# A change to a kernel

A Trainium2 kernel in raw Bass. Each change is traced through the code before it is run; then its result is given, and at the end why.

## The inputs

From the reference program:

~~~python
kernel_name = 'mk_perceiver_d1_seqx_r4_1ae3d5'
~~~

The reference program's inputs, by name, type and shape:

~~~text
x: float32 [2, 64, 256]
ctx_1024: float32 [2, 1024, 256]
L0_xattn_Wq: float32 [256, 1024]
L0_xattn_Wkv: float32 [256, 2048]
L0_xattn_null_key: float32 [64]
L0_xattn_null_value: float32 [64]
L0_xattn_Wout: float32 [1024, 256]
L0_xattn_bout: float32 [256]
L0_attn_Wq: float32 [256, 256]
L0_attn_Wk: float32 [256, 256]
L0_attn_Wv: float32 [256, 512]
L0_attn_Wg: float32 [256, 512]
L0_attn_Wgk1: float32 [256, 16]
L0_attn_Wgk2: float32 [16, 256]
L0_attn_bgk2: float32 [256]
L0_attn_Wo: float32 [512, 256]
L0_attn_g_norm_weight: float32 [128]
L0_ffn_wg: float32 [256, 8]
L0_ffn_fc1_w: float32 [8, 1024, 256]
L0_ffn_fc1_b: float32 [8, 1024]
L0_ffn_fc2_w: float32 [8, 1024, 256]
L0_ffn_fc2_b: float32 [8, 256]
L0_ffn_ln_gamma: float32 [256]
L0_ffn_ln_beta: float32 [256]
~~~

## The kernel

This version passes the check below. Parts that the changes do not touch are left out, as marked.

~~~python
from contextlib import ExitStack
import numpy as np
import concourse.bass as bass
from concourse import mybir
F32 = mybir.dt.float32
F32R = mybir.dt.float32r
BF16 = mybir.dt.bfloat16
U32 = mybir.dt.uint32
ALU = mybir.AluOpType
ACT = mybir.ActivationFunctionType
AX = mybir.AxisListType
P = 128
B, S, D = 2, 64, 256
# ... lines 14 to 16 left out
DC = D // P
CK = 256
# ... lines 19 to 24 left out
PK = PG // KT
LH, LDK, LDV, LR = 4, 64, 128, 16
LEVELS = [32, 16, 8, 4, 2, 1]
NL = len(LEVELS)
GATE_NORM = 16.0
E, FH = 8, 1024
FC = FH // P
N_TOK = B * S
CAP = 2 * int(1.25 * ((N_TOK + E - 1) // E))
SLOTS = 64
# ... lines 35 to 41 stand in the diff
    t = np.arange(P)
    c[:, C_EYE:C_EYE + P] = np.eye(P)
# ... lines 44 to 49 stand in the diff
        cols = t[right]
        same = block[:, None] == block[None, cols]
        c[:, C_MASK + n * 64:C_MASK + (n + 1) * 64] = same & ~right[:, None]
        u, at = t[:, None], t[None, :]
        in_right = (u >= edge[None, :]) & (u <= at)
        in_left = (u > at) & (u < edge[None, :])
        c[:, C_DECAY + n * P:C_DECAY + (n + 1) * P] = np.where(right[None, :], in_right, in_left)
    c[:, C_SLOT:] = np.arange(1, E * SLOTS + 1)
    return c
def block_kernel(nc, a, out):
    with ExitStack() as whole:
        def sem(name):
            return whole.enter_context(nc.semaphore(name))
        def alloc(stack, name, shape, dt=F32):
            return stack.enter_context(nc.sbuf_tensor(name, shape, dt))
        ps = whole.enter_context(nc.psum_tensor("ps", [P, 8, 512], F32))
        def keep(name, shape, dt=F32):
            return alloc(whole, name, shape, dt)
        const = keep("const", [P, C_WIDTH])
        eye = const[:, C_EYE:C_EYE + P]
# ... lines 70 to 75 stand in the diff
        x0 = keep("x0", [P, D])
        x1 = keep("x1", [P, D])
        x2 = keep("x2", [P, D])
        xn = keep("xn", [P, D])
        xnT = keep("xnT", [P, DC, P])
        bout = keep("bout", [P, D])
        gamma = keep("gamma", [P, D])
        beta = keep("beta", [P, D])
        gnorm = keep("gnorm", [P, LDV])
        stat = keep("stat", [P, 4, 16])
        w_lq = keep("w_lq", [P, DC, LH * LDK])
        w_lk = keep("w_lk", [P, DC, LH * LDK])
        w_lv = keep("w_lv", [P, DC, LH * LDV])
        w_lg = keep("w_lg", [P, DC, LH * LDV])
        w_lo = keep("w_lo", [P, LH, D])
        w_gk1 = keep("w_gk1", [P, DC, LR])
        w_gk2 = keep("w_gk2", [32, LH * LDK])
        w_route = keep("w_route", [P, DC, E])
        b1 = keep("b1", [P, E, FC])
        b2 = keep("b2", [P, E // 2, D])
# ... lines 96 to 117 left out
        w_out = alloc(attn_b, "w_out", [P, FC, D])
# ... lines 119 to 123 left out
        mixedT = alloc(attn_b, "mixedT", [P, FC, P])
# ... lines 125 to 127 left out
        w1, w2 = [], []
# ... lines 129 to 133 left out
        lkT = alloc(lin, "lkT", [P, 2, P])
        lowT = alloc(lin, "lowT", [32, P])
        gate = alloc(lin, "gate", [P, 4, LH * LDK])
        lv = alloc(lin, "lv", [P, LH * LDV])
        silu = alloc(lin, "silu", [P, 2, LH * LDV])
        decay = alloc(lin, "decay", [P, 2, NL, P])
        kx = alloc(lin, "kx", [P, 2, NL, P])
        qx = alloc(lin, "qx", [P, 2, NL, 2, 64])
        att = alloc(lin, "att", [P, LH, P])
        lo = alloc(lin, "lo", [P, 3, LH * LDV])
        loT = decay[:, 0, 0:LH]
# ... lines 145 to 155 stand in the diff
        hu = alloc(moe, "hu", [P, FC, 2, CAP])
# ... lines 157 to 163 stand in the diff
        null_sums = sem("null_sums")
        half_ready = sem("half_ready")
        warmer_ready = sem("warmer_ready")
# ... lines 167 to 175 left out
        ld_exp = [sem(f"ld_exp{e}") for e in range(E)]
        st_out = sem("st_out")
# ... lines 178 to 181 left out
        xn_ready = sem("xn_ready")
# ... lines 183 to 204 left out
        mixT_ready = sem("mixT_ready")
        mixT_half = sem("mixT_half")
        den_psum = sem("den_psum")
# ... lines 208 to 213 stand in the diff
        logit_psum = sem("logit_psum")
        qk_psum = sem("qk_psum")
        qk_ready = sem("qk_ready")
        v_psum = sem("v_psum")
        v_ready = sem("v_ready")
        g_psum = sem("g_psum")
        gln_ready = sem("gln_ready")
        g_ready = sem("g_ready")
        dec_psum = sem("dec_psum")
# ... lines 223 to 228 stand in the diff
        lo_psum = sem("lo_psum")
        sq_ready = sem("sq_ready")
        ms_ready = sem("ms_ready")
        lr_ready = sem("lr_ready")
        lo_ready = sem("lo_ready")
        loT_psum = sem("loT_psum")
        loT_ready = sem("loT_ready")
# ... lines 236 to 243 stand in the diff
        xd_psum = sem("xd_psum")
        xd_ready = sem("xd_ready")
        gated_ready = sem("gated_ready")
# ... lines 247 to 255 left out
        y_ready = sem("y_ready")
        c_psum = sem("c_psum")
# ... lines 258 to 260 left out
        STEPS = NU * KT
        AHEAD = KT + 1
# ... lines 263 to 268 stand in the diff
            return (5, 7)[g]
        block = whole.enter_context(nc.Block())
        @block.sync
        def _(sp):
            def load_ctxT(n):
                if n >= 2:
                    sp.wait_ge(ctxT_ready, n - 1)
                cols = slice(n * CK, (n + 1) * CK)
                sp.dma_start(stage_t[:, n % 2], a["ctxT"][:, cols].rearrange("(c p) n -> p c n", p=P)).then_inc(ld_ctxT[n], 16)
            def load_ctx(n):
                if n >= 2:
                    sp.wait_ge(ctx_ready, n - 1)
                rows = slice(n * CK, (n + 1) * CK)
                sp.dma_start(stage_n[:, n % 2], a["ctx"][rows].rearrange("(t p) d -> p t d", p=P)).then_inc(ld_ctx[n], 16)
# ... lines 283 to 290 left out
            sp.dma_start(x0[:], a["x"]).then_inc(ld_x, 16)
            sp.dma_start(const[:, 0:C_STRICT], a["const"][:, 0:C_STRICT]).then_inc(ld_eye, 16)
# ... lines 293 to 308 left out
            for e in range(E):
                half = SLOTS * (e % 2)
                sp.dma_start(b2[half:half + SLOTS, e // 2, :],
                             a["b2"][e:e + 1, :].broadcast_to([SLOTS, D])).then_inc(ld_small, 16)
            sp.dma_start(w_v[:], a["Wkv"][:, INNER:2 * INNER].rearrange("(c p) n -> p c n", p=P)).then_inc(ld_wv, 16)
            sp.dma_start(w_out[:], chunked("Wout")).then_inc(ld_wv, 16)
            load_ctxT(2)
            load_ctx(2)
            sp.dma_start(w_lq[:], chunked("lWq")).then_inc(ld_lin, 16)
            sp.dma_start(w_lk[:], chunked("lWk")).then_inc(ld_lin, 16)
            sp.dma_start(w_lv[:], chunked("lWv")).then_inc(ld_lin, 16)
            sp.dma_start(w_lg[:], chunked("lWg")).then_inc(ld_lin, 16)
            sp.dma_start(w_lo[:], chunked("lWo")).then_inc(ld_lin, 16)
            sp.dma_start(w_gk1[:], chunked("Wgk1")).then_inc(ld_lin, 16)
            sp.dma_start(w_gk2[0:LR + 1], a["Wgk2b"]).then_inc(ld_lin, 16)
            sp.dma_start(w_route[:], chunked("wg")).then_inc(ld_lin, 16)
# ... lines 325 to 327 left out
            for e in range(E):
                if e == 0:
                    sp.wait_ge(ctx_ready, B * NC)
                if e == 1:
                    sp.wait_ge(k_psum, STEPS)
                if e == 2:
                    sp.wait_ge(mix_done, STEPS)
                    sp.wait_ge(esum_ready, STEPS)
                if e == 7:
                    sp.wait_ge(wo_psum, 1)
# ... lines 338 to 344 stand in the diff
            nc.gpsimd.memset(warmer[:], 0.5).then_inc(warmer_ready, 1)
            nc.gpsimd.memset(minus_half[:], -0.5).then_inc(half_ready, 1)
            pool.wait_ge(half_ready, 1)
            for n in range(3):
                pool.wait_ge(var_ready, n + 1)
                nc.gpsimd.tensor_tensor(stat[:, n, 9:10], stat[:, n, 8:9], minus_half[:, 0:1], ALU.pow).then_inc(rstd_ready, 1)
                if n == 0:
# ... lines 352 to 356 left out
                    pool.wait_ge(ld_eye, 16)
                    nc.gpsimd.tensor_tensor(ex_sum[0:H].rearrange("p h b q -> p h (b q)"),
                                            null_ex[0:H].unsqueeze(1).broadcast_to([H, H, P]),
                                            eye[0:H, 0:H].unsqueeze(2).broadcast_to([H, H, P]),
                                            ALU.mult).then_inc(null_sums, 1)
# ... lines 362 to 368 stand in the diff
                    nc.gpsimd.memset(hT[:], 0.0).then_inc(zero_ready, 1)
            pool.wait_ge(var_ready, 4)
            nc.gpsimd.tensor_tensor(stat[:, 3, 9:10], stat[:, 3, 8:9], minus_half[:, 0:1], ALU.pow).then_inc(rstd_ready, 1)
        @block.scalar
        def _(act):
            seq = [0]
            def link(ins):
                seq[0] += 1
                ins.then_inc(act_seq, 1)
                act.wait_ge(act_seq, seq[0])
            def copy(dst, src, done):
                nc.scalar.activation(dst, src, ACT.Copy).then_inc(done, 1)
# ... lines 381 to 384 left out
            def keys_tanh(kp):
# ... lines 386 to 389 left out
                src = ps[:, K_BANK + kp % 2].rearrange("p (j n) -> p j n", j=PK)
                nc.scalar.activation(keys[:, u % 2, PK * i:PK * (i + 1)], src, ACT.Tanh).then_inc(k_ready, 1)
# ... lines 392 to 397 left out
            for j in range(2):
                act.wait_ge(q_psum, j + 1)
                src = ps[:, 1 + j].rearrange("p (j t) -> p j t", t=P)
                nc.scalar.activation(qT[:, 4 * j:4 * j + 4], src, ACT.Tanh).then_inc(q_tanh, 1)
# ... lines 402 to 406 left out
            nc.scalar.activation(null_ex[0:H], ps[0:H, 3, 0:P], ACT.Exp, scale=DH ** -0.5).then_inc(null_ready, 1)
            for s in range(STEPS):
# ... lines 409 to 414 left out
                nc.scalar.activation(ex_h[:, r], ps[:, S_BANK + s % 2], ACT.Exp, scale=DH ** -0.5).then_inc(e_ready, 1)
                if s + AHEAD < STEPS:
                    keys_tanh(s + AHEAD)
            act.preload_act_table_set("natural_log_exp_and_others")
            for g in range(G):
                act.wait_ge(mix_done, STEPS - (G - 1 - g) * KT)
                copy(mixT[:, 1, HG * g:HG * (g + 1), B - 1, :],
                     ps[:, mix_bank(1, g)].rearrange("p (h q) -> p h q", q=S), mixT_half)
            act.wait_ge(xnT_psum, 2)
            copy(xnT[:], ps[:, 0, 0:DC * P].rearrange("p (c t) -> p c t", c=DC), xnT_ready)
            act.wait_ge(logit_psum, 1)
# ... lines 426 to 458 stand in the diff
                        act.wait_ge(hT_ready, 2 * (n - 1) + half + 1)
                    nc.scalar.activation(ht[:, 4 * half:4 * half + 4], hu[:, 4 * half:4 * half + 4], ACT.Tanh,
                                         scale=0.5).then_inc(ht_ready, 1)
                if n == 0:
                    act.wait_ge(gatedT_psum, 1)
                    copy(gatedT[:], ps[:, 3].rearrange("p (n t) -> p n t", t=P), gatedT_ready)
        @block.vector
        def _(dve):
            V = nc.vector
            seq = [0]
            def link(ins):
                seq[0] += 1
                ins.then_inc(dve_seq, 1)
                dve.wait_ge(dve_seq, seq[0])
            def norm_stats(n, src):
                link(V.bn_stats(stat[:, n, 0:6], src))
                link(V.bn_aggr(stat[:, n, 6:8], stat[:, n, 0:6]))
                V.tensor_scalar(stat[:, n, 8:9], stat[:, n, 7:8], LN_EPS, None, ALU.add).then_inc(var_ready, 1)
            def normalise(n, dst, src):
                dve.wait_ge(rstd_ready, n + 1)
                return V.tensor_scalar(dst, src, stat[:, n, 6:7], stat[:, n, 9:10], ALU.subtract, ALU.mult)
            def low_part(dst, full, high):
                return V.tensor_tensor(dst, full, high.bitcast(F32), ALU.subtract)
# ... lines 482 to 527 left out
            for s in range(STEPS):
# ... lines 529 to 534 left out
                low_part(ex_l[:, r], ex[:, r], ex_h[:, r]).then_inc(el_ready, 1)
# ... lines 536 to 541 left out
                V.tensor_tensor(total, total, tile, ALU.add).then_inc(esum_ready, 1)
# ... lines 543 to 549 left out
            def finish_group(g):
                dve.wait_ge(den_psum, g + 1)
                link(V.reciprocal(share[:, g], ps[:, den_bank(g)].rearrange("p (j t) -> p j t", t=P)))
                dve.wait_ge(o_psum, g + 1)
                V.tensor_tensor(mixedT[:, PG * g:PG * (g + 1)], ps[:, value_bank(g)].rearrange("p (j t) -> p j t", t=P),
                                share[:, g], ALU.mult).then_inc(o_ready, 1)
            evacuate(NU - 2, 1)
# ... lines 557 to 572 stand in the diff
                rows = slice(64 * r, 64 * r + 64)
# ... lines 574 to 596 stand in the diff
                mask = const[:, C_MASK + 64 * n:C_MASK + 64 * n + 64].bitcast(U32).rearrange("p (m l) -> p m l", l=half)
                mask = mask.unsqueeze(1).broadcast_to([P, LH, 64 // half, half])
                dst = att[:].rearrange("p h (m w l) -> p h m w l", w=2, l=half)[:, :, :, 1, :]
                ins = V.copy_predicated(dst, mask, src)
                if n + 1 < NL:
# ... lines 602 to 665 stand in the diff
                    chunks = slice(4 * half, 4 * half + 4)
                    dve.wait_ge(hidT_psum, 2 * n + half + 1)
                    if n >= 1:
                        dve.wait_ge(hT_ready, 2 * (n - 1) + half + 1)
                    bias = b1[:, 2 * n:2 * n + 2, chunks].rearrange("p e c -> p c e").unsqueeze(3)
                    V.tensor_tensor(hu[:, chunks],
                                    ps[:, 6 + half].rearrange("p (c e s) -> p c e s", c=4, e=2)[:, :, :, 0:CAP],
                                    bias.broadcast_to([P, 4, 2, CAP]), ALU.add).then_inc(hu_ready, 1)
                for half in range(2):
# ... lines 675 to 678 left out
                    V.scalar_tensor_tensor(out=hT[:, n % 2, chunks, :, 0:CAP], in0=ht[:, chunks], scalar=1.0,
                                           in1=hu[:, chunks], op0=ALU.add, op1=ALU.mult).then_inc(hT_ready, 1)
            def rows_out(n):
# ... lines 682 to 690 stand in the diff
            bias_and_silu(2)
            bias_and_silu(3)
# ... lines 693 to 705 stand in the diff
            MM = nc.tensor.matmul
            def warm(n, bank):
                for _ in range(n):
                    MM(ps[:, bank], warmer[:, 0:P], warmer[:], start=True, stop=True)
            def transpose_xn(n):
                pe.wait_ge(xn_ready, n + 1)
# ... lines 712 to 719 left out
            def project_keys(kp):
# ... lines 721 to 727 left out
                for j in range(PK):
                    cols = slice((PK * i + j) * P, (PK * i + j + 1) * P)
# ... lines 730 to 770 left out
            def values(g):
                pe.wait_ge(mixT_ready, 2 * DC + g + 1)
                pe.wait_ge(mixT_half, g + 1)
                pe.wait_ge(ld_wv, 32)
                for j in range(PG):
                    for half in range(DC):
                        for r in range(2):
                            h = HG * g + 2 * j + r
                            last = MM(ps[64 * r:64 * r + 64, value_bank(g), j * P:(j + 1) * P],
                                      w_v[:, half, h * DH:(h + 1) * DH],
                                      mixT[:, half, h].rearrange("p b q -> p (b q)"), start=False,
# ... lines 782 to 793 stand in the diff
            warm(6, 7)
            project_keys(0)
# ... lines 796 to 828 left out
            denominators(1)
            null_values(1)
# ... lines 831 to 905 stand in the diff
                for half in range(2):
                    if n:
                        pe.wait_ge(hid_ready, 2 * (n - 1) + half + 1)
                    for c in range(DC):
                        for j in range(2):
                            e = 2 * n + j
                            last = MM(ps[SLOTS * j:SLOTS * (j + 1), half], xd[:, c, e * SLOTS:(e + 1) * SLOTS],
                                      w1[e][:, c, half * 512:(half + 1) * 512], start=c == 0, stop=c == DC - 1)
                    last.then_inc(f1_psum, 1)
            def turn(n):
                for half in range(2):
# ... lines 917 to 919 left out
                    for c in range(4):
                        last = nc.tensor.transpose(ps[:, 6 + half, c * P:(c + 1) * P],
                                                   hid[:, (4 * half + c) * P:(4 * half + c + 1) * P], eye)
# ... lines 923 to 947 stand in the diff
            combine(0)
# ... lines 949 to 959 stand in the diff
    "lWq": "L0_attn_Wq", "lWk": "L0_attn_Wk", "lWv": "L0_attn_Wv", "lWg": "L0_attn_Wg", "lWo": "L0_attn_Wo",
    "Wgk1": "L0_attn_Wgk1", "gnorm": "L0_attn_g_norm_weight", "wg": "L0_ffn_wg", "fc2": "L0_ffn_fc2_w",
    "b2": "L0_ffn_fc2_b", "gamma": "L0_ffn_ln_gamma", "beta": "L0_ffn_ln_beta",
# ... lines 963 to 991 left out
~~~

## The check

Each version is built for the chip and then run in the instruction-level simulator with its race detector on. The run must end, and the outputs must be finite and agree with the reference within bounds. A version can fail by a data race, a semaphore race, a deadlock, NaN or inf, wrong values, a read of memory that it has not written, or a refusal by the build. The simulator fills memory that was never written with NaN and refuses most reads of bytes that still belong to an earlier tile.

## Change 1, to the kernel above

~~~diff
--- before.py
+++ after.py
@@ -35,7 +35,7 @@
 LN_EPS = 1e-5
 GATE_EPS = 1.1920929e-07
 assert B * S == P and CAP <= SLOTS
-C_EYE, C_ONES, C_STRICT, C_IOTA8, C_MASK, C_DECAY, C_SLOT = 0, 128, 256, 384, 392, 776, 1544
+C_EYE, C_ONES, C_STRICT, C_IOTA8, C_FIRST, C_MASK, C_DECAY, C_SLOT = 0, 128, 256, 384, 392, 400, 784, 1552
 C_WIDTH = C_SLOT + E * SLOTS
 def shape_constants():
     c = np.zeros((P, C_WIDTH), np.float32)
@@ -44,6 +44,7 @@
     c[:, C_STRICT:C_STRICT + P] = t[:, None] < t[None, :]
     c[:, C_ONES:C_ONES + P] = 1.0
     c[:, C_IOTA8:C_IOTA8 + E] = np.arange(E)
+    c[:, C_FIRST:C_FIRST + E] = np.arange(E) * SLOTS + 1
     for n, half in enumerate(LEVELS):
         block, right = t // (2 * half), t // half % 2 == 1
         edge = block * 2 * half + half
@@ -70,6 +71,7 @@
         strict = const[:, C_STRICT:C_STRICT + P]
         ones = const[:, C_ONES:C_ONES + P]
         iota8 = const[:, C_IOTA8:C_IOTA8 + E]
+        first_slot = const[:, C_FIRST:C_FIRST + E]
         slot_no = const[:, C_SLOT:C_SLOT + E * SLOTS]
         minus_half = keep("minus_half", [P, LH])
         warmer = keep("warmer", [P, 512], BF16)
@@ -145,11 +147,23 @@
         lstat = alloc(lin, "lstat", [P, 4, LH])
         lin.close()
         moe = whole
-        rt = alloc(moe, "rt", [P, 16, 8])
-        rt_idx = alloc(moe, "rt_idx", [P, 8], U32)
-        pick = alloc(moe, "pick", [P, 2, E])
-        onehot = alloc(moe, "onehot", [P, E * SLOTS])
-        gated = alloc(moe, "gated", [P, E * SLOTS])
+        top = alloc(moe, "top", [P, E])
+        top_idx = alloc(moe, "top_idx", [P, E], U32)
+        below = alloc(moe, "below", [P, E])
+        top_exp = alloc(moe, "top_exp", [P, E])
+        gate_sum = alloc(moe, "gate_sum", [P, 4])
+        gates = alloc(moe, "gates", [P, 2])
+        pick = alloc(moe, "pick", [P, 2, E], BF16)
+        kept = alloc(moe, "kept", [P, 2, E])
+        place = alloc(moe, "place", [P, 2, E])
+        picked = alloc(moe, "picked", [P, 2, E])
+        slot = alloc(moe, "slot", [P, 2])
+        strict_b = alloc(moe, "strict_b", [P, P], BF16)
+        ones_b = alloc(moe, "ones_b", [P, P], BF16)
+        xn_h = alloc(moe, "xn_h", [P, D], F32R)
+        xn_l = alloc(moe, "xn_l", [P, D], F32R)
+        onehot = alloc(moe, "onehot", [P, E * SLOTS], F32R)
+        gated = alloc(moe, "gated", [P, 2, E * SLOTS])
         gatedT = alloc(moe, "gatedT", [P, E // 2, P])
         xd = alloc(moe, "xd", [P, DC, E * SLOTS])
         hid = alloc(moe, "hid", [P, FH])
@@ -157,7 +171,7 @@
         ht = alloc(moe, "ht", [P, FC, 2, CAP])
         hT = alloc(moe, "hT", [P, 2, FC, 2, SLOTS])
         ysb = alloc(moe, "ysb", [P, 2, D])
-        fin = alloc(moe, "fin", [P, 3, D])
+        fin = alloc(moe, "fin", [P, 2, D])
         ld_x = sem("ld_x")
         ld_eye = sem("ld_eye")
         ld_const = sem("ld_const")
@@ -208,6 +222,7 @@
         o_psum = sem("o_psum")
         o_ready = sem("o_ready")
         wo_psum = sem("wo_psum")
+        x0_ready = sem("x0_ready")
         x1_ready = sem("x1_ready")
         low_psum = sem("low_psum")
         low_ready = sem("low_ready")
@@ -223,6 +238,9 @@
         dec_ready = sem("dec_ready")
         gtanh_ready = sem("gtanh_ready")
         kx_ready = sem("kx_ready")
+        kx_pool = sem("kx_pool")
+        gain_ready = sem("gain_ready")
+        own_ready = sem("own_ready")
         qx_ready = sem("qx_ready")
         lev_psum = sem("lev_psum")
         att_ready = sem("att_ready")
@@ -236,8 +254,10 @@
         lw_psum = sem("lw_psum")
         x2_ready = sem("x2_ready")
         rl_psum = sem("rl_psum")
-        rd_ready = sem("rd_ready")
-        rexp_ready = sem("rexp_ready")
+        below_ready = sem("below_ready")
+        top_exp_ready = sem("top_exp_ready")
+        triangle_ready = sem("triangle_ready")
+        xn_split = sem("xn_split")
         pick_ready = sem("pick_ready")
         loc_psum = sem("loc_psum")
         oh_ready = sem("oh_ready")
@@ -263,6 +283,7 @@
         def mix_bank(half, g):
             return 2 * half + g
         K_BANK, S_BANK = 4, 6
+        Y_BANK = (2, 5)
         def den_bank(g):
             return (4, 6)[g]
         def value_bank(g):
@@ -338,7 +359,7 @@
                 sp.dma_start(w1[e][:], a["fc1T"][e].rearrange("(c p) n -> p c n", p=P)).then_inc(ld_exp[e], 16)
                 sp.dma_start(w2[e][:], a["fc2"][e].rearrange("(c p) n -> p c n", p=P)).then_inc(ld_exp[e], 16)
             sp.wait_ge(out_ready, 1)
-            sp.dma_start(out, fin[:, 2, :]).then_inc(st_out, 16)
+            sp.dma_start(out, fin[:, 1, :]).then_inc(st_out, 16)
             sp.wait_ge(st_out, 16)
         @block.gpsimd
         def _(pool):
@@ -362,7 +383,21 @@
                     pool.wait_ge(wo_psum, 1)
                     nc.gpsimd.memset(lowT[:], 1.0).then_inc(zero_ready, 1)
                     nc.gpsimd.memset(lqT[:], 0.0).then_inc(zero_ready, 1)
+                    pool.wait_ge(ld_const, 16)
+                    nc.gpsimd.tensor_copy(strict_b[:], strict).then_inc(triangle_ready, 1)
+                    nc.gpsimd.tensor_copy(ones_b[:], ones).then_inc(triangle_ready, 1)
                 if n == 1:
+                    pool.wait_ge(dec_ready, 3)
+                    pool.wait_ge(qk_ready, 3)
+                    for pair in range(2):
+                        nc.gpsimd.tensor_tensor(kx[:, pair, 4:NL], decay[:, pair, 4:NL],
+                                                lkT[:, pair].unsqueeze(1).broadcast_to([P, NL - 4, P]),
+                                                ALU.mult).then_inc(kx_pool, 1)
+                    pool.wait_ge(v_ready, 2)
+                    nc.gpsimd.tensor_tensor(lo[:, 1].rearrange("p (h d) -> p h d", d=LDV),
+                                            silu[:, 1].rearrange("p (h d) -> p h d", d=LDV),
+                                            gnorm[:].unsqueeze(1).broadcast_to([P, LH, LDV]),
+                                            ALU.mult).then_inc(gain_ready, 1)
                     pool.wait_ge(ms_ready, 1)
                     nc.gpsimd.tensor_tensor(lstat[:, 2], lstat[:, 1], minus_half[:], ALU.pow).then_inc(lr_ready, 1)
                 if n == 2:
@@ -426,33 +461,40 @@
             link(nc.scalar.activation(gate[:, 0], ps[:, 3, 0:D], ACT.Abs))
             link(nc.scalar.activation(gate[:, 1], gate[:, 0], ACT.Exp, scale=-1.0))
             nc.scalar.activation(gate[:, 2], gate[:, 1], ACT.Ln, bias=1.0).then_inc(gln_ready, 1)
-            act.preload_act_table_set("exp_and_others")
             act.wait_ge(v_psum, 1)
             copy(lv[:], ps[:, 4], v_ready)
             for pair in range(2):
                 act.wait_ge(dec_psum, pair + 1)
-                bank = (6, 2)[pair]
-                src = ps[:, bank:bank + 2, :].rearrange("p a n -> p (a n)")[:, 0:NL * P]
-                nc.scalar.activation(decay[:, pair].rearrange("p l t -> p (l t)"), src, ACT.Exp,
+                nc.scalar.activation(decay[:, pair, 0:4], ps[:, 6 + pair].rearrange("p (l t) -> p l t", t=P), ACT.Exp,
                                      scale=1.0 / GATE_NORM).then_inc(dec_ready, 1)
+            act.wait_ge(dec_psum, 3)
+            nc.scalar.activation(decay[:, :, 4:NL], ps[:, 2].rearrange("p (j l t) -> p j l t", j=2, t=P), ACT.Exp,
+                                 scale=1.0 / GATE_NORM).then_inc(dec_ready, 1)
+            act.preload_act_table_set("exp_and_others")
             act.wait_ge(g_psum, 1)
             nc.scalar.activation(silu[:, 0], ps[:, 5], ACT.Tanh, scale=0.5).then_inc(gtanh_ready, 1)
             act.wait_ge(lo_psum, 1)
-            nc.scalar.activation(lo[:, 0], ps[:, 2], ACT.Square).then_inc(sq_ready, 1)
-            act.wait_ge(loT_psum, 1)
-            copy(loT[:], ps[:, 3].rearrange("p (c t) -> p c t", t=P), loT_ready)
+            for h in range(2):
+                nc.scalar.activation(lo[:, 0, h * LDV:(h + 1) * LDV], ps[:, 2, h * LDV:(h + 1) * LDV], ACT.Square,
+                                     accum_out=lstat[:, 0, h:h + 1]).then_inc(sq_ready, 1)
+            for half in range(2):
+                act.wait_ge(loT_psum, half + 1)
+                copy(loT[:, 2 * half:2 * half + 2], ps[:, 6 + half, 0:2 * P].rearrange("p (c t) -> p c t", t=P), loT_ready)
             act.wait_ge(xnT_psum, 3)
             copy(xnT[:], ps[:, 0, 0:DC * P].rearrange("p (c t) -> p c t", c=DC), xnT_ready)
-            act.wait_ge(rd_ready, 1)
-            nc.scalar.activation(rt[:, 2], rt[:, 1], ACT.Exp, accum_out=rt[:, 3, 0:1]).then_inc(rexp_ready, 1)
-            act.wait_ge(xd_psum, 2)
-            copy(xd[:, 1], ps[:, 5], xd_ready)
+            act.wait_ge(below_ready, 1)
+            nc.scalar.activation(top_exp[:], below[:], ACT.Exp, accum_out=gate_sum[:, 0:1]).then_inc(top_exp_ready, 1)
+            act.wait_ge(xd_psum, 1)
+            copy(xd[:, :, 0:P], ps[:, 6, 0:DC * P].rearrange("p (c n) -> p c n", c=DC), xd_ready)
             for n in range(E // 2):
                 for half in range(2):
                     act.wait_ge(f1_psum, 2 * n + half + 1)
                     if n >= 1:
                         act.wait_ge(hidT_psum, 2 * (n - 1) + half + 1)
                     copy(hid[:, half * 512:(half + 1) * 512], ps[:, half], hid_ready)
+                    if n == 0 and half == 0:
+                        act.wait_ge(xd_psum, 3)
+                        copy(xd[:, 1, P:], ps[:, 5, 0:E * SLOTS - P], xd_ready)
                 for half in range(2):
                     act.wait_ge(hu_ready, 2 * n + half + 1)
                     if n >= 1:
@@ -557,16 +599,15 @@
             finish_group(0)
             evacuate(NU - 1, 1)
             dve.wait_ge(ld_small, 16 * (5 + E))
-            V.tensor_tensor(x1[:], x0[:], bout[:], ALU.add).then_inc(x1_ready, 1)
+            V.tensor_tensor(x0[:], x0[:], bout[:], ALU.add).then_inc(x0_ready, 1)
             finish_group(1)
             dve.wait_ge(wo_psum, 1)
-            dve.wait_ge(x1_ready, 1)
-            link(V.tensor_tensor(x1[:], x1[:], ps[:, 2, 0:D], ALU.add))
-            norm_stats(1, x1[:])
-            normalise(1, xn[:], x1[:]).then_inc(xn_ready, 1)
+            norm_stats(1, ps[:, 2, 0:D])
+            normalise(1, xn[:], ps[:, 2, 0:D]).then_inc(xn_ready, 1)
+            V.tensor_copy(x1[:], ps[:, 2, 0:D]).then_inc(x1_ready, 1)
             dve.wait_ge(low_psum, 1)
             dve.wait_ge(zero_ready, 5)
-            V.tensor_copy(lowT[0:LR], ps[0:LR, 2, 0:P]).then_inc(low_ready, 1)
+            V.tensor_copy(lowT[0:LR], ps[0:LR, 3, 0:P]).then_inc(low_ready, 1)
             dve.wait_ge(qk_psum, 1)
             qk = ps[:, 1].rearrange("p (w j t) -> p w j t", w=2, j=2)
             for r in range(2):
@@ -574,23 +615,32 @@
                 V.tensor_scalar(lqT[rows, :, r, :], qk[rows, 0], LDK ** -0.5, None, ALU.mult).then_inc(qk_ready, 1)
             V.tensor_copy(lkT[:], qk[:, 1]).then_inc(qk_ready, 1)
             dve.wait_ge(gln_ready, 1)
-            V.scalar_tensor_tensor(out=gate[:, 3], in0=ps[:, 3, 0:D], scalar=0.0, in1=gate[:, 2], op0=ALU.min,
+            V.scalar_tensor_tensor(out=gate[:, 3], in0=ps[:, 3, D:2 * D], scalar=0.0, in1=gate[:, 2], op0=ALU.min,
                                    op1=ALU.subtract).then_inc(g_ready, 1)
+            dve.wait_ge(lev_psum, 1)
+            V.tensor_tensor(att[:], ps[:, 0].rearrange("p (h t) -> p h t", t=P),
+                            eye.unsqueeze(1).broadcast_to([P, LH, P]), ALU.mult).then_inc(own_ready, 1)
             dve.wait_ge(qk_ready, 3)
-            for pair in range(2):
-                dve.wait_ge(dec_ready, pair + 1)
-                V.tensor_tensor(kx[:, pair], decay[:, pair],
-                                lkT[:, pair].unsqueeze(1).broadcast_to([P, NL, P]), ALU.mult).then_inc(kx_ready, 1)
-                for n, half in enumerate(LEVELS):
+            def decayed_queries(pair, levels):
+                for n in levels:
+                    half = LEVELS[n]
                     right = lqT[:, pair].rearrange("p r (m w l) -> p r m w l", w=2, l=half)[:, :, :, 1, :]
                     dec = decay[:, pair, n].rearrange("p (m w l) -> p m w l", w=2, l=half)[:, :, 1, :]
                     dec = dec.unsqueeze(1).broadcast_to([P, 2, 64 // half, half])
                     V.tensor_tensor(qx[:, pair, n].rearrange("p r (m l) -> p r m l", l=half), right, dec,
                                     ALU.mult).then_inc(qx_ready, 1)
-            dve.wait_ge(ld_const, 16)
-            dve.wait_ge(lev_psum, 1)
-            link(V.tensor_tensor(att[:], ps[:, 0].rearrange("p (h t) -> p h t", t=P),
-                                 eye.unsqueeze(1).broadcast_to([P, LH, P]), ALU.mult))
+            for pair in range(2):
+                dve.wait_ge(dec_ready, pair + 1)
+                V.tensor_tensor(kx[:, pair, 0:4], decay[:, pair, 0:4],
+                                lkT[:, pair].unsqueeze(1).broadcast_to([P, 4, P]), ALU.mult).then_inc(kx_ready, 1)
+                decayed_queries(pair, range(4))
+            dve.wait_ge(dec_ready, 3)
+            for pair in range(2):
+                decayed_queries(pair, range(4, NL))
+            dve.wait_ge(gtanh_ready, 1)
+            V.scalar_tensor_tensor(out=silu[:, 1], in0=silu[:, 0], scalar=1.0, in1=ps[:, 5], op0=ALU.add,
+                                   op1=ALU.mult).then_inc(v_ready, 1)
+            dve.wait_ge(own_ready, 1)
             for n, half in enumerate(LEVELS):
                 dve.wait_ge(lev_psum, 2 + n // 2)
                 src = ps[:, (1, 6, 7)[n // 2], 256 * (n % 2):256 * (n % 2) + 256].rearrange("p (h m l) -> p h m l", h=LH, l=half)
@@ -602,64 +652,64 @@
                     link(ins)
                 else:
                     ins.then_inc(att_ready, 1)
-            dve.wait_ge(gtanh_ready, 1)
-            link(V.scalar_tensor_tensor(out=silu[:, 1], in0=silu[:, 0], scalar=1.0, in1=ps[:, 5], op0=ALU.add,
-                                        op1=ALU.mult))
-            V.scalar_tensor_tensor(out=lo[:, 1].rearrange("p (h d) -> p h d", d=LDV),
-                                   in0=silu[:, 1].rearrange("p (h d) -> p h d", d=LDV), scalar=0.5,
-                                   in1=gnorm[:].unsqueeze(1).broadcast_to([P, LH, LDV]), op0=ALU.mult,
-                                   op1=ALU.mult).then_inc(v_ready, 1)
-            dve.wait_ge(sq_ready, 1)
-            link(V.tensor_reduce(lstat[:, 0], lo[:, 0].rearrange("p (h d) -> p h d", d=LDV), AX.X, ALU.add))
-            V.tensor_scalar(lstat[:, 1], lstat[:, 0], 1.0 / LDV, LN_EPS, ALU.mult, ALU.add).then_inc(ms_ready, 1)
+            dve.wait_ge(lo_psum, 2)
+            for h in range(2, LH):
+                mine = ps[:, 3, (h - 2) * LDV:(h - 1) * LDV]
+                V.scalar_tensor_tensor(out=lo[:, 0, h * LDV:(h + 1) * LDV], in0=mine, scalar=1.0, in1=mine,
+                                       op0=ALU.mult, op1=ALU.mult, accum_out=lstat[:, 0, h:h + 1]).then_inc(sq_ready, 1)
+            dve.wait_ge(sq_ready, 4)
+            V.tensor_scalar(lstat[:, 1], lstat[:, 0], 4.0 / LDV, 4.0 * LN_EPS, ALU.mult, ALU.add).then_inc(ms_ready, 1)
             dve.wait_ge(lr_ready, 1)
-            link(V.tensor_tensor(lo[:, 2].rearrange("p (h d) -> p h d", d=LDV),
-                                 ps[:, 2].rearrange("p (h d) -> p h d", d=LDV),
-                                 lstat[:, 2].unsqueeze(2).broadcast_to([P, LH, LDV]), ALU.mult))
-            dve.wait_ge(v_ready, 2)
-            V.tensor_tensor(lo[:, 0], lo[:, 2], lo[:, 1], ALU.mult).then_inc(lo_ready, 1)
+            dve.wait_ge(gain_ready, 1)
+            for h in range(LH):
+                V.scalar_tensor_tensor(out=lo[:, 2, h * LDV:(h + 1) * LDV],
+                                       in0=ps[:, 2 + h // 2, (h % 2) * LDV:(h % 2 + 1) * LDV],
+                                       scalar=lstat[:, 2, h:h + 1], in1=lo[:, 1, h * LDV:(h + 1) * LDV],
+                                       op0=ALU.mult, op1=ALU.mult).then_inc(lo_ready, 1)
             dve.wait_ge(lw_psum, 1)
-            link(V.tensor_tensor(x2[:], x1[:], ps[:, 4, 0:D], ALU.add))
-            norm_stats(2, x2[:])
-            normalise(2, xn[:], x2[:]).then_inc(xn_ready, 1)
-            V.tensor_tensor(x2[:], x2[:], beta[:], ALU.add).then_inc(x2_ready, 1)
+            norm_stats(2, ps[:, 4, 0:D])
+            normalise(2, xn[:], ps[:, 4, 0:D]).then_inc(xn_ready, 1)
+            V.tensor_tensor(x2[:], ps[:, 4, 0:D], beta[:], ALU.add).then_inc(x2_ready, 1)
+            dve.wait_ge(xn_ready, 3)
+            link(V.tensor_copy(xn_h[:], xn[:]))
+            low_part(xn_l[:], xn[:], xn_h[:]).then_inc(xn_split, 1)
             dve.wait_ge(rl_psum, 1)
             logits = ps[:, 1, 0:E]
-            link(V.max(rt[:, 0], logits))
-            link(V.max_index(rt_idx[:], rt[:, 0], logits))
-            V.tensor_scalar(rt[:, 1], rt[:, 0], rt[:, 0, 0:1], None, ALU.subtract).then_inc(rd_ready, 1)
-            idx = rt[:, 4, 0:2]
-            link(V.tensor_copy(idx, rt_idx[:, 0:2]))
+            link(V.max(top[:], logits))
+            link(V.max_index(top_idx[:], top[:], logits))
+            V.tensor_tensor(pick[:], iota8.unsqueeze(1).broadcast_to([P, 2, E]),
+                            top_idx[:, 0:2].unsqueeze(2).broadcast_to([P, 2, E]), ALU.is_equal).then_inc(pick_ready, 1)
+            V.tensor_scalar(below[:], top[:], top[:, 0:1], None, ALU.subtract).then_inc(below_ready, 1)
+            dve.wait_ge(top_exp_ready, 1)
+            link(V.tensor_reduce(gate_sum[:, 1:2], top_exp[:, 0:2], AX.X, ALU.add))
+            link(V.scalar_tensor_tensor(out=gate_sum[:, 2:3], in0=gate_sum[:, 0:1], scalar=GATE_EPS,
+                                        in1=gate_sum[:, 1:2], op0=ALU.mult, op1=ALU.max))
+            link(V.reciprocal(gate_sum[:, 3:4], gate_sum[:, 2:3]))
+            link(V.tensor_scalar(gates[:], top_exp[:, 0:2], gate_sum[:, 3:4], None, ALU.mult))
+            dve.wait_ge(loc_psum, 1)
+            places = ps[:, 2, 0:2 * E].rearrange("p (k e) -> p k e", k=2)
+            V.tensor_tensor(place[:], places, first_slot.unsqueeze(1).broadcast_to([P, 2, E]),
+                            ALU.add)
+            link(V.scalar_tensor_tensor(out=kept[:], in0=places, scalar=float(CAP), in1=pick[:], op0=ALU.is_lt,
+                                        op1=ALU.mult))
             for k in range(2):
-                V.tensor_scalar(pick[:, k], iota8, rt[:, 4, k:k + 1], None, ALU.is_equal).then_inc(pick_ready, 1)
-            dve.wait_ge(loc_psum, 1)
-            dve.wait_ge(pick_ready, 2)
-            taken = rt[:, 5:7]
-            link(V.tensor_tensor(taken, ps[:, 2, 0:2 * E].rearrange("p (k e) -> p k e", k=2), pick[:], ALU.mult))
-            link(V.tensor_reduce(rt[:, 7, 0:2], taken, AX.X, ALU.add))
-            link(V.tensor_scalar(rt[:, 8, 0:2], rt[:, 7, 0:2], float(CAP), None, ALU.is_lt))
-            link(V.scalar_tensor_tensor(out=rt[:, 9, 0:2], in0=idx, scalar=float(SLOTS), in1=rt[:, 7, 0:2],
-                                        op0=ALU.mult, op1=ALU.add))
-            link(V.scalar_tensor_tensor(out=rt[:, 10, 0:2], in0=rt[:, 9, 0:2], scalar=1.0, in1=rt[:, 8, 0:2],
-                                        op0=ALU.add, op1=ALU.mult))
-            slot = [rt[:, 10, k:k + 1] for k in range(2)]
-            link(V.tensor_scalar(onehot[:], slot_no, slot[0], None, ALU.is_equal))
-            V.scalar_tensor_tensor(out=onehot[:], in0=slot_no, scalar=slot[1], in1=onehot[:], op0=ALU.is_equal,
-                                   op1=ALU.add).then_inc(oh_ready, 1)
-            dve.wait_ge(rexp_ready, 1)
-            link(V.reciprocal(rt[:, 3, 1:2], rt[:, 3, 0:1]))
-            link(V.tensor_scalar(rt[:, 11, 0:2], rt[:, 2, 0:2], rt[:, 3, 1:2], None, ALU.mult))
-            link(V.tensor_reduce(rt[:, 12, 0:1], rt[:, 11, 0:2], AX.X, ALU.add))
-            link(V.tensor_scalar(rt[:, 12, 1:2], rt[:, 12, 0:1], GATE_EPS, None, ALU.max))
-            link(V.reciprocal(rt[:, 12, 2:3], rt[:, 12, 1:2]))
-            link(V.tensor_scalar(rt[:, 13, 0:2], rt[:, 11, 0:2], rt[:, 12, 2:3], None, ALU.mult))
-            dve.wait_ge(xd_psum, 1)
-            V.tensor_copy(xd[:, 0], ps[:, 3]).then_inc(xd_ready, 1)
-            dve.wait_ge(oh_ready, 1)
-            link(V.tensor_scalar(gated[:], slot_no, slot[0], rt[:, 13, 0:1], ALU.is_equal, ALU.mult))
+                ins = V.scalar_tensor_tensor(out=picked[:, k], in0=kept[:, k], scalar=1.0, in1=place[:, k],
+                                             op0=ALU.mult, op1=ALU.mult, accum_out=slot[:, k:k + 1])
+            link(ins)
+            def one_hot(cols):
+                link(V.tensor_scalar(onehot[:, cols], slot_no[:, cols], slot[:, 0:1], None, ALU.is_equal))
+                V.scalar_tensor_tensor(out=onehot[:, cols], in0=slot_no[:, cols], scalar=slot[:, 1:2],
+                                       in1=onehot[:, cols].bitcast(F32), op0=ALU.is_equal, op1=ALU.add).then_inc(oh_ready, 1)
+            one_hot(slice(0, P))
+            one_hot(slice(P, E * SLOTS))
             dve.wait_ge(xd_psum, 2)
-            link(V.tensor_scalar(onehot[:], slot_no, slot[1], rt[:, 13, 1:2], ALU.is_equal, ALU.mult))
-            V.tensor_tensor(gated[:], gated[:], onehot[:], ALU.add).then_inc(gated_ready, 1)
+            V.tensor_copy(xd[:, 0, P:], ps[:, 3, 0:E * SLOTS - P]).then_inc(xd_ready, 1)
+            def gated_one_hot():
+                for k in range(2):
+                    ins = V.tensor_scalar(gated[:, k], slot_no, slot[:, k:k + 1], gates[:, k:k + 1], ALU.is_equal,
+                                          ALU.mult)
+                link(ins)
+                V.tensor_tensor(gated[:, 0], gated[:, 0], gated[:, 1], ALU.add).then_inc(gated_ready, 1)
             dve.wait_ge(zero_ready, 6)
             def bias_and_silu(n):
                 for half in range(2):
@@ -682,9 +732,10 @@
                 dve.wait_ge(y_psum, n + 1)
                 if n >= 2:
                     dve.wait_ge(c_psum, n - 1)
-                V.scalar_tensor_tensor(out=ysb[:, n % 2], in0=ps[:, 2, 0:D], scalar=0.5, in1=b2[:, n],
+                V.scalar_tensor_tensor(out=ysb[:, n % 2], in0=ps[:, Y_BANK[n % 2], 0:D], scalar=0.5, in1=b2[:, n],
                                        op0=ALU.mult, op1=ALU.add).then_inc(y_ready, 1)
             bias_and_silu(0)
+            gated_one_hot()
             rows_out(0)
             bias_and_silu(1)
             rows_out(1)
@@ -693,13 +744,12 @@
             rows_out(2)
             rows_out(3)
             dve.wait_ge(c_psum, E // 2)
-            link(V.tensor_tensor(fin[:, 0], xn[:], ps[:, 4, 0:D], ALU.add))
-            norm_stats(3, fin[:, 0])
-            link(V.scalar_tensor_tensor(out=fin[:, 1], in0=fin[:, 0], scalar=stat[:, 3, 6:7], in1=gamma[:],
+            norm_stats(3, ps[:, 4, 0:D])
+            link(V.scalar_tensor_tensor(out=fin[:, 0], in0=ps[:, 4, 0:D], scalar=stat[:, 3, 6:7], in1=gamma[:],
                                         op0=ALU.subtract, op1=ALU.mult))
             dve.wait_ge(rstd_ready, 4)
             dve.wait_ge(x2_ready, 1)
-            V.scalar_tensor_tensor(out=fin[:, 2], in0=fin[:, 1], scalar=stat[:, 3, 9:10], in1=x2[:],
+            V.scalar_tensor_tensor(out=fin[:, 1], in0=fin[:, 0], scalar=stat[:, 3, 9:10], in1=x2[:],
                                    op0=ALU.mult, op1=ALU.add).then_inc(out_ready, 1)
         @block.tensor
         def _(pe):
@@ -782,12 +832,17 @@
                                       stop=j == PG - 1 and half == DC - 1, skip_group_check=True)
                 last.then_inc(o_psum, 1)
             def output(g):
+                if g == 0:
+                    pe.wait_ge(x0_ready, 1)
+                    pe.wait_ge(mixT_half, 1)
+                    MM(ps[:, 2, 0:D], eye, x0[:], start=True, stop=False)
                 pe.wait_ge(o_ready, g + 1)
                 for n in range(4 * g, 4 * g + 4):
-                    last = MM(ps[:, 2, 0:D], mixedT[:, n], w_out[:, n], start=n == 0, stop=n == FC - 1)
+                    last = MM(ps[:, 2, 0:D], mixedT[:, n], w_out[:, n], start=False, stop=n == FC - 1)
                 if g == G - 1:
                     last.then_inc(wo_psum, 1)
             pe.wait_ge(warmer_ready, 1)
+            WARM = (4, 0, 0, 0, 4, 4, 2, 0)
             warm(9, 7)
             pe.wait_ge(ld_eye, 16)
             transpose_xn(0)
@@ -831,75 +886,103 @@
             output(0)
             values(1)
             output(1)
+            warm(WARM[0], 7)
             transpose_xn(1)
+            warm(WARM[1], 7)
             pe.wait_ge(xnT_ready, 2)
             pe.wait_ge(ld_lin, 16 * 8)
             pe.wait_ge(ld_const, 16)
             for c in range(DC):
-                last = MM(ps[0:LR, 2, 0:P], w_gk1[:, c], xnT[:, c], start=c == 0, stop=c == DC - 1)
+                last = MM(ps[0:LR, 3, 0:P], w_gk1[:, c], xnT[:, c], start=c == 0, stop=c == DC - 1)
             last.then_inc(low_psum, 1)
-            for w, weight in enumerate((w_lq, w_lk)):
+            def queries_or_keys(w, weight):
                 for j in range(2):
                     for c in range(DC):
                         last = MM(ps[:, 1, (2 * w + j) * P:(2 * w + j + 1) * P], weight[:, c, j * P:(j + 1) * P],
                                   xnT[:, c], start=c == 0, stop=c == DC - 1)
-            last.then_inc(qk_psum, 1)
+                return last
+            queries_or_keys(0, w_lq)
             pe.wait_ge(low_ready, 1)
-            MM(ps[:, 3, 0:LH * LDK], lowT[0:LR + 1], w_gk2[0:LR + 1], start=True, stop=True).then_inc(logit_psum, 1)
+            MM(ps[:, 3, D:2 * D], lowT[0:LR + 1], w_gk2[0:LR + 1], start=True, stop=True).then_inc(logit_psum, 1)
+            queries_or_keys(1, w_lk).then_inc(qk_psum, 1)
             for c in range(DC):
                 last = MM(ps[:, 4], xnT[:, c], w_lv[:, c], start=c == 0, stop=c == DC - 1)
             last.then_inc(v_psum, 1)
-            for c in range(DC):
-                last = MM(ps[:, 5], xnT[:, c], w_lg[:, c], start=c == 0, stop=c == DC - 1)
-            last.then_inc(g_psum, 1)
-            pe.wait_ge(g_ready, 1)
-            for pair in range(2):
-                bank = (6, 2)[pair]
-                lhs = gate[:, 3, pair * P:(pair + 1) * P]
-                MM(ps[:, bank], lhs, const[:, C_DECAY:C_DECAY + 512], start=True, stop=True)
-                MM(ps[:, bank + 1, 0:NL * P - 512], lhs, const[:, C_DECAY + 512:C_DECAY + NL * P], start=True,
-                   stop=True).then_inc(dec_psum, 1)
             pe.wait_ge(qk_ready, 3)
             for pair in range(2):
                 last = MM(ps[:, 0, 2 * pair * P:2 * (pair + 1) * P], lkT[:, pair], lqT[:, pair], start=True, stop=True)
             last.then_inc(lev_psum, 1)
-            pe.wait_ge(kx_ready, 2)
+            pe.wait_ge(g_ready, 1)
+            for pair in range(2):
+                MM(ps[:, 6 + pair], gate[:, 3, pair * P:(pair + 1) * P], const[:, C_DECAY:C_DECAY + 4 * P], start=True,
+                   stop=True).then_inc(dec_psum, 1)
+            for pair in range(2):
+                last = MM(ps[:, 2, 2 * pair * P:2 * (pair + 1) * P], gate[:, 3, pair * P:(pair + 1) * P],
+                          const[:, C_DECAY + 4 * P:C_DECAY + NL * P], start=True, stop=True)
+            last.then_inc(dec_psum, 1)
+            for c in range(DC):
+                last = MM(ps[:, 5], xnT[:, c], w_lg[:, c], start=c == 0, stop=c == DC - 1)
+            last.then_inc(g_psum, 1)
+            warm(WARM[2], 1)
             pe.wait_ge(dec_ready, 2)
             for n in range(NL):
-                pe.wait_ge(qx_ready, NL + n + 1)
+                if n == 4:
+                    pe.wait_ge(kx_pool, 2)
                 for pair in range(2):
+                    if n < 4:
+                        pe.wait_ge(kx_ready, pair + 1)
+                        pe.wait_ge(qx_ready, 4 * pair + n + 1)
+                    else:
+                        pe.wait_ge(qx_ready, 8 + 2 * pair + n - 4 + 1)
                     at = 256 * (n % 2) + 128 * pair
                     last = MM(ps[:, (1, 6, 7)[n // 2], at:at + 128], kx[:, pair, n], qx[:, pair, n], start=True,
                               stop=True)
                 if n % 2:
                     last.then_inc(lev_psum, 1)
+            warm(WARM[3], 5)
             pe.wait_ge(att_ready, 1)
-            pe.wait_ge(v_ready, 1)
+            pe.wait_ge(v_ready, 2)
             for h in range(LH):
-                last = MM(ps[:, 2, h * LDV:(h + 1) * LDV], att[:, h], lv[:, h * LDV:(h + 1) * LDV], start=True,
-                          stop=True)
-            last.then_inc(lo_psum, 1)
-            pe.wait_ge(lo_ready, 1)
+                last = MM(ps[:, 2 + h // 2, (h % 2) * LDV:(h % 2 + 1) * LDV], att[:, h], lv[:, h * LDV:(h + 1) * LDV],
+                          start=True, stop=True)
+                if h % 2:
+                    last.then_inc(lo_psum, 1)
+            pe.wait_ge(x1_ready, 1)
+            MM(ps[:, 4, 0:D], eye, x1[:], start=True, stop=False)
+            warm(WARM[4], 0)
             for h in range(LH):
-                last = nc.tensor.transpose(ps[:, 3, h * P:(h + 1) * P], lo[:, 0, h * P:(h + 1) * P], eye)
-            last.then_inc(loT_psum, 1)
-            pe.wait_ge(loT_ready, 1)
+                pe.wait_ge(lo_ready, h + 1)
+                last = nc.tensor.transpose(ps[:, 6 + h // 2, (h % 2) * P:(h % 2 + 1) * P], lo[:, 2, h * P:(h + 1) * P], eye)
+                if h % 2:
+                    last.then_inc(loT_psum, 1)
             for h in range(LH):
-                last = MM(ps[:, 4, 0:D], loT[:, h], w_lo[:, h], start=h == 0, stop=h == LH - 1)
+                pe.wait_ge(loT_ready, h // 2 + 1)
+                last = MM(ps[:, 4, 0:D], loT[:, h], w_lo[:, h], start=False, stop=h == LH - 1)
             last.then_inc(lw_psum, 1)
+            warm(WARM[5], 7)
             transpose_xn(2)
             pe.wait_ge(xnT_ready, 3)
             for c in range(DC):
                 last = MM(ps[:, 1, 0:E], xnT[:, c], w_route[:, c], start=c == 0, stop=c == DC - 1)
             last.then_inc(rl_psum, 1)
-            pe.wait_ge(pick_ready, 2)
-            MM(ps[:, 2, 0:2 * E], strict, pick[:].rearrange("p k e -> p (k e)"), start=True, stop=False,
+            pe.wait_ge(x2_ready, 1)
+            MM(ps[:, 4, 0:D], eye, xn[:], start=True, stop=False)
+            pe.wait_ge(triangle_ready, 2)
+            pe.wait_ge(pick_ready, 1)
+            MM(ps[:, 2, 0:2 * E], strict_b[:], pick[:].rearrange("p k e -> p (k e)"), start=True, stop=False,
                skip_group_check=True)
-            MM(ps[:, 2, E:2 * E], ones, pick[:, 0], start=False, stop=True, skip_group_check=True).then_inc(loc_psum, 1)
+            MM(ps[:, 2, E:2 * E], ones_b[:], pick[:, 0], start=False, stop=True, skip_group_check=True).then_inc(loc_psum, 1)
+            warm(WARM[6], 7)
+            def dispatch(dst, c, cols):
+                MM(dst, xn_h[:, c * P:(c + 1) * P], onehot[:, cols], start=True, stop=False)
+                return MM(dst, xn_l[:, c * P:(c + 1) * P], onehot[:, cols], start=False, stop=True)
+            pe.wait_ge(xn_split, 1)
             pe.wait_ge(oh_ready, 1)
             for c in range(DC):
-                MM(ps[:, (3, 5)[c]], xn[:, c * P:(c + 1) * P], onehot[:], start=True, stop=True).then_inc(xd_psum, 1)
-            pe.wait_ge(xd_ready, 2)
+                last = dispatch(ps[:, 6, c * P:(c + 1) * P], c, slice(0, P))
+            last.then_inc(xd_psum, 1)
+            warm(WARM[7], 7)
+            pe.wait_ge(xd_ready, 1)
             def up(n):
                 for j in range(2):
                     pe.wait_ge(ld_exp[2 * n + j], 32)
@@ -923,25 +1006,29 @@
                     last.then_inc(hidT_psum, 1)
             def down(n):
                 pe.wait_ge(hT_ready, 2 * n + 2)
-                if n:
-                    pe.wait_ge(y_ready, n)
+                if n >= 2:
+                    pe.wait_ge(y_ready, n - 1)
                 for c in range(FC):
                     for j in range(2):
-                        last = MM(ps[SLOTS * j:SLOTS * (j + 1), 2, 0:D], hT[:, n % 2, c, j], w2[2 * n + j][:, c],
+                        last = MM(ps[SLOTS * j:SLOTS * (j + 1), Y_BANK[n % 2], 0:D], hT[:, n % 2, c, j], w2[2 * n + j][:, c],
                                   start=c == 0, stop=c == FC - 1)
                 last.then_inc(y_psum, 1)
             def combine(n):
                 pe.wait_ge(y_ready, n + 1)
                 if n == 0:
                     pe.wait_ge(gatedT_ready, 1)
-                MM(ps[:, 4, 0:D], gatedT[:, n], ysb[:, n % 2], start=n == 0, stop=n == E // 2 - 1).then_inc(c_psum, 1)
+                MM(ps[:, 4, 0:D], gatedT[:, n], ysb[:, n % 2], start=False, stop=n == E // 2 - 1).then_inc(c_psum, 1)
             up(0)
+            pe.wait_ge(oh_ready, 2)
+            for c in range(DC):
+                dispatch(ps[:, (3, 5)[c], 0:E * SLOTS - P], c, slice(P, E * SLOTS)).then_inc(xd_psum, 1)
             turn(0)
+            pe.wait_ge(xd_ready, 3)
+            up(1)
             pe.wait_ge(gated_ready, 1)
             for n in range(E // 2):
-                last = nc.tensor.transpose(ps[:, 3, n * P:(n + 1) * P], gated[:, n * P:(n + 1) * P], eye)
+                last = nc.tensor.transpose(ps[:, 3, n * P:(n + 1) * P], gated[:, 0, n * P:(n + 1) * P], eye)
             last.then_inc(gatedT_psum, 1)
-            up(1)
             down(0)
             turn(1)
             up(2)
@@ -949,11 +1036,11 @@
             down(1)
             turn(2)
             up(3)
+            combine(1)
             turn(3)
-            combine(1)
             down(2)
+            down(3)
             combine(2)
-            down(3)
             combine(3)
 _PLAIN = {
     "Wq": "L0_xattn_Wq", "Wkv": "L0_xattn_Wkv", "Wout": "L0_xattn_Wout", "bout": "L0_xattn_bout",
~~~

### Trace

1. Hunks in order.
   - Constants: C_FIRST is inserted, and later offsets move by 8.
   - Allocations: the `rt` family is replaced by `top`, `below`, `kept`, `place`, `slot`, `strict_b`, `ones_b`, `xn_h`, `xn_l`. `gated` doubles and `fin` shrinks to 2.
   - Semaphores: x0_ready, kx_pool, gain_ready, own_ready, below_ready, top_exp_ready, triangle_ready and xn_split are added. rd_ready and rexp_ready go.
   - Y_BANK = (2, 5), and the store reads `fin[:, 1]`.
   - Pool: bf16 copies of the triangles, `kx` levels 4..5, and the gain product.
   - ACT: decay split over banks 6, 7, 2; squares for h 0..1; loT halves; first xd piece; late xd[1].
   - DVE: residuals through PSUM, low rank from bank 3 columns 0:P, gate from bank 3 columns D:2D, split queries, new routing, gated later.
   - PE: eye matmuls seed banks 2 and 4, logits move to bank 3 columns D:2D, and levels, lo, dispatch, up/down/combine are reordered.

2. Constants. C_FIRST = 392..399, C_MASK = 400 plus 6×64 = 784, C_DECAY = 784 plus 6×128 = 1552 = C_SLOT. The slices close exactly. The first load covers columns below C_STRICT, so `eye` comes under ld_eye; PE waits `ld_const` before low rank, and DVE's use of masks follows lev_psum from that PE stream.

3. Cross-attention output. PE runs `MM(ps[:, 2, 0:D], eye, x0[:], start=True...)` after x0_ready 1 and `mixT_half` 1. Bank 2 held mix_bank(1,0), which ACT copied before that increment. Later matmuls use start=False and add x0. DVE waits wo_psum 1 and then reads bank 2 three times. The next PE write to bank 2 is the decay product after `g_ready`, which DVE raises after those reads. Ordered.

4. Low rank and gate logits, followed by column.
   - PE writes low rank to `ps[0:LR, 3, 0:P]`: 16 partitions, columns 0..127.
   - DVE copies it to lowT and raises low_ready.
   - PE then writes `MM(ps[:, 3, D:2 * D], lowT[0:LR + 1], w_gk2[0:LR + 1]...)`, columns 256..511, and raises logit_psum.
   - DVE reads `in0=ps[:, 3, D:2 * D]` for min(z, 0). That matches.
   - ACT, after logit_psum 1, still runs `link(nc.scalar.activation(gate[:, 0], ps[:, 3, 0:D], ACT.Abs))`. This is a context line, columns 0..255.
   
   Does any write put the logits in columns 0..255? The only matmul raising logit_psum targets 256..511. Columns 0..255 hold low-rank values on partitions 0..15 (columns 0..127). The rest is the last contents of mix_bank(1, 1) = 3, which ACT copied as a full 512-column bank into mixT. Nothing printed overwrites them in between.

5. Kind of failure in step 4. The bytes were written, and per the Trainium skill's PSUM page a first_mm clears bits and leaves bytes outside the output readable, so they are finite leftovers. The read is ordered: the mix copies precede the low-rank write, PE writes in order, and ACT waits logit_psum. DVE's read of low rank ended before low_ready. So this gives neither a race nor NaN. The gate becomes min(z, 0) − ln(1 + exp(−|w|)) with w unrelated to z. For z near 0 the second term should be about 0.69; with |w| = 3 it is 0.05. Over 32 tokens at 1/16, decay changes from about exp(−1.4) to about exp(−0.1). Levels, att and lo change, then x2 and routing. That is a finite error on every schedule.

6. Decay and levels. PE writes banks 6 and 7, then both 256-column pieces in bank 2: dec_psum 1, 2, 3. ACT waits match. Level n=0 needs kx_ready 1, 2 and qx_ready 1, 5; n=3 needs 4 and 8; n=4 needs kx_pool 2 and qx_ready 9, 11; n=5 needs 10, 12. DVE issues 4+4+2+2 = 12. Counts agree.

7. lo. Squares: ACT reads bank 2 for h 0..1 and DVE reads bank 3 for h 2..3, giving sq_ready 4. The factor 4/LDV with 4·eps halves the reciprocal root, replacing the dropped 0.5. DVE's instruction has `in0=mine` and `in1=mine`, both in PSUM. The Trainium skill's PSUM page allows VectorE one PSUM tensor input and says a second reads as zeros. This would also damage heads 2 and 3 on the chip; whether the builder refuses it or the simulator models it is not shown, so it remains a second risk.

8. Pool's early copies. `strict_b` and `ones_b` are allocated after `lin.close()`, yet Pool writes them at n == 0, before lin's buffers finish. If the space is reused from lin's base, they sit about 450 to 960 bytes in, and Pool's wait on `ld_const`, the only one between its own `lqT` memset and these copies, does not cover that memset. That would be a race. The lines placing lin and lqT are left out and the allocator's reuse is not shown, so it stays possible rather than proven.

9. Routing. `place` carries no increment, but the following `kept` is linked, and the Trainium skill describes VectorE's queue as strict FIFO, so the linked completion covers it. top_exp sums: both gates are divided by max(sum·eps, pair sum), the old normalisation multiplied through. `pick` in bf16 holds 0 and 1 exactly. No fault in the arithmetic.

10. Experts. xd_ready: ACT's first piece gives 1; DVE and ACT give 3, which PE awaits before up(1). up(0) uses columns 0..127 only, available at 1. ACT copies hid half 0 and then waits xd_psum 3, which PE raises after up(0) without waiting on hid half 1, since up(0) has n = 0. No cycle. down(2) waits y_ready 1 and down(3) y_ready 2; banks 2 and 5 alternate. Bank 5's late xd read precedes xd_ready 3, hence down(1). combine(3) waits y_ready 4. DVE's rows_out(2) needs c_psum 1 and rows_out(3) needs c_psum 2; combine(1) precedes down(2). Progress holds.

11. Weighing. The certain fault on printed lines is ACT reading bank 3 columns 0..255 while the logits sit in 256..511; it produces finite wrong decays on every schedule. The two-PSUM-input square (a possible refusal) and the aliasing of `strict_b` (a possible race) depend on unseen matters. The forecast is a run that ends with finite outputs that disagree with the reference.

Verdict before the run: it gives wrong values (chance of passing: 4 in 100).

### Result

The version was refused by the build.

~~~text
AssertionError: scalar_tensor_tensor: in0 and in1 cannot both be in PSUM; an instruction reads at most one non-scalar input from PSUM (copy one to SBUF first)
  line 1076, in kernel: block_kernel(nc, a, out)
  line 507, in block_kernel: @block.vector
  line 658, in _: V.scalar_tensor_tensor(out=lo[:, 0, h * LDV:(h + 1) * LDV], in0=mine, scalar=1.0, in1=mine,
~~~

## Trying a fix

Step 7 named this fault as a second risk: `in0=mine` and `in1=mine` both view bank 3, and the build refuses two PSUM inputs. One factor must come from SBUF; `lo[:, 2]` is still free. Steps 4 and 8 name what this hid: the `Abs` columns, and triangle copies likely inside `lin`.

~~~diff
--- before.py
+++ after.py
@@ -384,7 +384,4 @@
                     nc.gpsimd.memset(lowT[:], 1.0).then_inc(zero_ready, 1)
                     nc.gpsimd.memset(lqT[:], 0.0).then_inc(zero_ready, 1)
-                    pool.wait_ge(ld_const, 16)
-                    nc.gpsimd.tensor_copy(strict_b[:], strict).then_inc(triangle_ready, 1)
-                    nc.gpsimd.tensor_copy(ones_b[:], ones).then_inc(triangle_ready, 1)
                 if n == 1:
                     pool.wait_ge(dec_ready, 3)
@@ -402,4 +399,7 @@
                     nc.gpsimd.tensor_tensor(lstat[:, 2], lstat[:, 1], minus_half[:], ALU.pow).then_inc(lr_ready, 1)
                 if n == 2:
+                    pool.wait_ge(ld_const, 16)
+                    nc.gpsimd.tensor_copy(strict_b[:], strict).then_inc(triangle_ready, 1)
+                    nc.gpsimd.tensor_copy(ones_b[:], ones).then_inc(triangle_ready, 1)
                     nc.gpsimd.memset(hT[:], 0.0).then_inc(zero_ready, 1)
             pool.wait_ge(var_ready, 4)
@@ -459,5 +459,5 @@
             copy(xnT[:], ps[:, 0, 0:DC * P].rearrange("p (c t) -> p c t", c=DC), xnT_ready)
             act.wait_ge(logit_psum, 1)
-            link(nc.scalar.activation(gate[:, 0], ps[:, 3, 0:D], ACT.Abs))
+            link(nc.scalar.activation(gate[:, 0], ps[:, 3, D:2 * D], ACT.Abs))
             link(nc.scalar.activation(gate[:, 1], gate[:, 0], ACT.Exp, scale=-1.0))
             nc.scalar.activation(gate[:, 2], gate[:, 1], ACT.Ln, bias=1.0).then_inc(gln_ready, 1)
@@ -656,5 +656,7 @@
             for h in range(2, LH):
                 mine = ps[:, 3, (h - 2) * LDV:(h - 1) * LDV]
-                V.scalar_tensor_tensor(out=lo[:, 0, h * LDV:(h + 1) * LDV], in0=mine, scalar=1.0, in1=mine,
+                link(V.tensor_copy(lo[:, 2, h * LDV:(h + 1) * LDV], mine))
+                V.scalar_tensor_tensor(out=lo[:, 0, h * LDV:(h + 1) * LDV], in0=mine, scalar=1.0,
+                                       in1=lo[:, 2, h * LDV:(h + 1) * LDV],
                                        op0=ALU.mult, op1=ALU.mult, accum_out=lstat[:, 0, h:h + 1]).then_inc(sq_ready, 1)
             dve.wait_ge(sq_ready, 4)
~~~

The square now takes one PSUM input, its SBUF copy is linked, and `sq_ready` 4 ends that use before `lo[:, 2]` is rewritten. ACT reads the logits' own columns. The triangle copies follow `var_ready` 3, when `lin` is finished, and PE still waits for both. No space is added and, apart from `dve_seq`, no count changes. The remaining risk is another refusal or a numerical fault in the new routing instructions, such as the mixed-dtype compare or the F32R dispatch. Chance of passing: 72 in 100.

The patched version passed the check.

The run confirms that the patched version builds and passes the check; it was not run on a chip. The patch cures the fault: one factor of the square now comes from SBUF. It gives up the early triangle copies, adds a linked DVE copy per head for heads 2 and 3, and puts `zero_ready` 6 behind both triangle copies. That move guessed at left-out lines placing `lin`. Neither it nor the `Abs` hunk was tested alone.

## Why change 1 failed

VectorE may take at most one tensor input from PSUM, and one slice named twice counts as two. The limit is in the build's message and on the Trainium skill's PSUM page. Before the change, ACT squared all four heads from bank 2 with one input, and DVE's `tensor_reduce` read the squares in `lo[:, 0]`, which is SBUF, so no instruction there had two PSUM inputs.

On a chip. The build refuses this version, so no program exists and nothing reaches a chip.

The trace in hindsight. Step 7 found the line and the rule, then left it as "a second risk" because "whether the builder refuses it or the simulator models it is not shown". Step 11 ranked the wrong gate columns first. The order of meeting was not weighed: a refused operand is met while the program is built, before any value exists.

Step 4's fault is real in the code: ACT reads `ps[:, 3, 0:D]` while the logits go to `ps[:, 3, D:2 * D]`. The patched version reads the logits' columns. How far the old read moves the outputs was not run.

Step 8's fault stays unproven. The patched version copies `strict_b` and `ones_b` at n == 2, after `var_ready` 3, so its run says nothing of the early copies. Its byte range, "about 450 to 960", assumes padding that is not printed. The widths before `strict_b` sum to 384 bytes, so the two tiles of 256 bytes would end at 896 if packed tightly; rounding each tile up to 32 bytes gives 448 to 960.

To carry over. When a change gives a VectorE instruction more than one tensor input, count those in PSUM, counting one slice used as both `in0` and `in1` as two; a pointer scalar does not count. Rank an operand that the build may refuse ahead of wrong values, since a refusal comes before any value exists.
